# A change to a kernel

A Trainium2 kernel in raw Bass. Each change is traced through the code before it is run; then its result is given, and at the end why.

## The inputs

From the reference program:

~~~python
kernel_name = 'mk_gnn_resnorm_d1_gnn_r8_4b4870'
~~~

The reference program's inputs, by name, type and shape:

~~~text
x: float32 [6250, 128]
src: int32 [200000]
dst: int32 [200000]
edge_type_32: int32 [200000]
node_type_16: int32 [6250]
L0_gnn_Wk: float32 [2, 16, 128, 128]
L0_gnn_Wq: float32 [2, 16, 128, 128]
L0_gnn_Wv: float32 [2, 16, 128, 128]
L0_gnn_Wa: float32 [2, 16, 128, 128]
L0_gnn_Watt: float32 [2, 8, 32, 16, 16]
L0_gnn_Wmsg: float32 [2, 8, 32, 16, 16]
L0_gnn_pri: float32 [2, 8, 32]
L0_gnn_skip: float32 [2, 16]
L0_gnn_ln_g: float32 [2, 128]
L0_gnn_ln_b: float32 [2, 128]
L0_gnn_ff_w: float32 [128, 128]
L0_gnn_ff_b: float32 [128]
~~~

## The kernel

This version passes the check below. Parts that the changes do not touch are left out, as marked.

~~~python
from contextlib import ExitStack
import numpy as np
from dataclasses import dataclass
import concourse.bass as bass
from concourse import mybir
F32 = mybir.dt.float32
BF16 = mybir.dt.bfloat16
I32 = mybir.dt.int32
ALU = mybir.AluOpType
ACT = mybir.ActivationFunctionType
AX = mybir.AxisListType.X
ds = bass.ds
P = 128
N, E, D = 6250, 200000, 128
H, HS, NT, RT, L = 8, 16, 16, 32, 2
# ... lines 16 to 18 left out
CT = 16
QT = CT // 4
NCH = -(-E // (2 * CT * P)) * 2
ET = NCH * CT
EP = ET * P
# ... lines 24 to 28 left out
NG = ET // GT
REC = D + H
# ... lines 31 to 42 left out
EB = 7
NGP = NS // GP
LEAD = 2
XEARLY = 36
QDUMP = NPAD + P
TP = 16
RING = 3
ROWS = 32
UNITS = 8
BANKS = 3
NPC = RT // TP
AHEAD = 3
ONE = 1
BIG = 1.0e30
INF = 8
EPS = 1e-5
EDGES_AT = [min(3 * n, NK) for n in range(NS + 1)]
RANKS_AT = [(EB * b + EB - 1) // 3 + 2 for b in range(NK // EB)]
ROWS_AT = [max(RANKS_AT[-1] + 5 + GP * g // 2, GP * g + GP - 1) for g in range(NGP)]
X_AT = [min(XRING + n + 2 * max(0, min(n - NK // 3 - 1, 6)), NS) for n in range(NS + 1)]
assert NK % SG == 0 and NK % EB == 0 and SG * NT <= P and ET % GT == 0 and FULL == P - 1 and CT * H == P and NS % GP == 0
def program(nc, x, src, dst, etype, ntype, Wk, Wq, Wv, Wa, Watt, Wmsg, pri, skip, ln_g, ln_b, ff_w, ff_b, out):
    whole = ExitStack()
    def dram(name, shape, dt=F32):
        return nc.dram_tensor(name, shape, dt, kind="Internal").ap()
    rank_d = dram("rank_d", (EP,))
    start_d = dram("start_d", (EP + P,))
    row_d = dram("row_d", (EP,))
    dstf_d = dram("dstf_d", (EP,))
    edge_d = dram("edge_d", (ET, 2 * P))
    local_d = dram("local_d", (EP + 2 * CT * P,), BF16)
    first_d = dram("first_d", (ET,), I32)
    span_d = dram("span_d", (2, ET))
    base_d = dram("base_d", (ET,))
    slow_d = dram("slow_d", (NCH,), I32)
    cont_d = dram("cont_d", (ET,))
    single_d = dram("single_d", (ET,))
    info_d = dram("info_d", (SLOTS, INF))
    node_d = dram("node_d", (NPAD, INF))
    q_d = dram("q_d", (QDUMP + NPAD, D))
    table_d = dram("table_d", (N * RT, 2 * D))
    part_d = dram("part_d", (EP, REC))
    max_d = dram("max_d", (ET * H, 2))
    names = set()
    def unique(name):
        while name in names:
            name += "_"
        names.add(name)
        return name
    def sb(stack, name, shape, dt=F32):
        return stack.enter_context(nc.sbuf_tensor(unique(name), shape, dt))
    def ps(stack, name, shape, dt=F32):
        return stack.enter_context(nc.psum_tensor(unique(name), shape, dt))
    ident = sb(whole, "ident", [P, P])
    before = sb(whole, "before", [P, P])
    lane = sb(whole, "lane", [P, P])
    lane_bf = sb(whole, "lane_bf", [P, P], BF16)
    part = sb(whole, "part", [P, 1])
    spread = sb(whole, "spread", [CT, P])
    ones = sb(whole, "ones", [P, P])
    zero_bf = sb(whole, "zero_bf", [P, P], BF16)
    local_c = sb(whole, "local_c", [P, ET + CT])
    row_c = sb(whole, "row_c", [P, ET + 2 * CT], I32)
    first_r = sb(whole, "first_r", [1, ET + 2 * CT], I32)
    slow_r = sb(whole, "slow_r", [1, NCH + 2], I32)
    last_i = sb(whole, "last_i", [P, NG], I32)
    node_i = sb(whole, "node_i", [P, NS], I32)
    piece_i = sb(whole, "piece_i", [P, NS, NPC], I32)
    qrow_i = sb(whole, "qrow_i", [P, NS], I32)
    part_i = sb(whole, "part_i", [P, NS], I32)
    type_c = sb(whole, "type_c", [P, NS])
    busy_c = sb(whole, "busy_c", [P, NS])
    block_t = sb(whole, "block_t", [1, NB], I32)
    h_sb = sb(whole, "h_sb", [P, NS, D])
    sems = {}
    prep = ExitStack()
    keep = {*(f"t_piece{r}" for r in range(RING)), *(f"p3_x{r}" for r in range(XRING)), "p1_info", "b_got0", "b_got1", "b_inf0", "b_inf1", "c_last", "c_x"}
    keep |= {f"t_q{r}" for r in range(3)} | {f"{tag}_agg{b}" for tag in ("t", "f") for b in range(4)} | {"f_out"}
    keep |= {f"e_kv{b}{q}" for b in range(2) for q in range(4)}
    def sem(name, scope=None):
        if name not in sems:
            sems[name] = (scope or whole).enter_context(nc.semaphore(name))
        return sems[name]
    def clear(names):
        with nc.Block() as block:
            @block.gpsimd
            def _(pool):
                for name in names:
                    pool.sem_clear(sems[name])
    def prep_sem(name):
        return sem(name, whole if name in keep else prep)
    lay = ExitStack()
    w_buf = sb(lay, "w_buf", [P, SLOTS])
    mid = ExitStack()
    edge_w0 = sb(mid, "edge_w0", [P, 2, RT, ROWS])
    tile_f = sb(mid, "tile_f", [P, NK])
    tile_i = sb(mid, "tile_i", [P, NK], I32)
    dump_c = sb(mid, "dump_c", [P, NK])
    info = sb(mid, "info", [P, NK, INF])
    def load_w(eng, w_qkv, l, s):
        for i, w in enumerate((Wq, Wk, Wv)):
            eng.dma_start(w_qkv[:, :, i * D:(i + 1) * D], w[l].rearrange("t i o -> i t o")).then_inc(s, 16)
    def load_edge_w(eng, edge_w, l, s_zero, s):
        eng.wait_ge(s_zero, 1)
        for i, w in enumerate((Watt, Wmsg)):
            for h in range(H):
                rows = slice(h * HS, (h + 1) * HS)
                cols = slice(h * HS % ROWS, h * HS % ROWS + HS)
                eng.dma_start(edge_w[rows, i, :, cols], w[l, h].rearrange("t i o -> i t o")).then_inc(s, 16)
    def load_pri(eng, pri_c, l, s):
        for h in range(H):
            eng.dma_start(pri_c[h * HS:(h + 1) * HS, :], pri[l:l + 1, h, :].broadcast_to([HS, RT])).then_inc(s, 16)
    def scale_edge_w(dve, edge_w, pri_c, s):
        for q in range(NPC):
            ts = slice(q * TP, (q + 1) * TP)
            dve.scalar_tensor_tensor(edge_w[:, 0, ts], edge_w[:, 0, ts], HS ** -0.5,
                                     pri_c[:, ts].unsqueeze(2).broadcast_to([P, TP, ROWS]), ALU.mult, ALU.mult).then_inc(s, 1)
    def w_qkv_of(w_buf):
        return w_buf[:, 0:NT * 3 * D].rearrange("p (t c) -> p t c", t=NT)
    def gather_x(pool, to, k, s):
        pool.indirect_dma_start(out=to, out_offset=None, in_=x,
                                in_offset=bass.IndirectOffsetOnAxis(ap=node_i[:, k:k + 1], axis=0),
                                bounds_check=N - 1, oob_is_err=False).then_inc(s, 16)
# ... lines 166 to 178 left out
    s_part = sb(pre, "s_part", [P, 1])
    same = sb(pre, "same", [P, P])
    earlier = sb(pre, "earlier", [P, P])
# ... lines 182 to 226 left out
    rank_ps = ps(pre, "rank_ps", [P, 512])
    turn_ps = ps(pre, "turn_ps", [P, 2, 512])
    count_ps = ps(pre, "count_ps", [NK, 512])
    col_ps = ps(pre, "col_ps", [P, 512])
    pos_ps = ps(pre, "pos_ps", [P, 512])
    off_ps = ps(pre, "off_ps", [P, 512])
    block_ps = ps(pre, "block_ps", [P, 512])
# ... lines 234 to 236 left out
    with nc.Block() as block:
# ... lines 238 to 240 left out
        s_load, s_rank, s_rankp, s_out, s_fill, s_ew, s_w = (prep_sem("p2_" + n) for n in (
            "load", "rank", "rankp", "out", "fill", "ew", "w"))
        s_load2, s_ready, s_turn, s_turned, s_dve, s_pe, s_out2, s_span, s_fast, s_base, s_win = (prep_sem("p3_" + n) for n in (
            "load", "ready", "turn", "turned", "dve", "pe", "out", "span", "fast", "base", "win"))
        @block.gpsimd
        def _(pool):
            pool.iota(part_int[:, 0:1], [[0, 1]], base=0, channel_multiplier=1).then_inc(s_const, 1)
            for tile, pattern, step in ((lane, [[1, P]], 0), (part, [[0, 1]], 1), (t_lane, [[0, P // NT], [1, NT]], 0),
# ... lines 249 to 269 left out
        def _(sp):
            sp.wait_ge(s_tset, 1)
            for i in range(SG):
                n = min(SC, N - i * SC)
                sp.dma_start(types[i * NT:(i + 1) * NT, 0:n], ntype[i * SC:i * SC + n].rearrange("(a n) -> a n", a=1).broadcast_to([NT, n])
# ... lines 275 to 286 left out
            for array, tile in ((rank_d, rank2[:]), (row_d, row_f[:])):
                sp.dma_start(array.rearrange("(p c) -> p c", p=P), tile).then_inc(s_out, 16)
            sp.dma_start(start_d[0:EP].rearrange("(p c) -> p c", p=P), start[:]).then_inc(s_out, 16)
            sp.wait_ge(s_out, 64)
# ... lines 291 to 311 left out
            sp.dma_start(first_r[0:1, 0:ET], first_d.rearrange("(a b) -> a b", a=1)).then_inc(s_out2, 16)
            sp.wait_ge(s_win, 1)
# ... lines 314 to 317 left out
        def _(dve):
# ... lines 319 to 332 left out
            dve.tensor_scalar(ident[:], lane[:], part[:], None, ALU.is_equal)
            dve.tensor_scalar(before[:], lane[:], part[:], None, ALU.is_gt)
# ... lines 335 to 338 left out
            dve.tensor_copy(s_part[:], part_int[:, 2:3]).then_inc(s_sort, 1)
            dve.wait_ge(s_sort, 2)
            dve.tensor_scalar(same[:], t_lane[:], t_part[:], None, ALU.is_equal)
            dve.tensor_scalar(seg[:], lane[:, 0:SG], s_part[:], None, ALU.is_equal).then_inc(s_sort, 1)
            dve.wait_ge(s_sort, 3)
            dve.scalar_tensor_tensor(earlier[:], s_lane[:], s_part[:], same[:], ALU.is_gt, ALU.mult)
            dve.tensor_scalar(t_lane[0:NT, :], t_lane[0:NT, :], part[0:NT, :], None, ALU.is_gt)
            dve.wait_ge(s_types, 16 * SG)
            dve.tensor_scalar(is_type[:], types[:], t_part[0:SG * NT, :], None, ALU.is_equal).then_inc(s_sort, 1)
# ... lines 348 to 363 left out
            dve.tensor_scalar(passed[:], lane[0:NT, 0:NB], off[0:NT, 3:4], None, ALU.is_ge).then_inc(s_sort, 1)
# ... lines 365 to 371 left out
            dve.tensor_copy(lane_bf[:], lane[:])
            dve.tensor_scalar(spread[:], iota_hp[0:CT, :], part[0:CT, :], -BIG, ALU.is_equal, ALU.mult)
# ... lines 374 to 384 left out
            dve.memset(local_c[:, ET:], 0.0)
            dve.memset(row_c[:, ET:], 0)
            dve.memset(first_r[:, ET:], 0)
            dve.memset(slow_r[:, NCH:], 0).then_inc(s_rank, 1)
            dve.wait_ge(s_rankp, 1)
            dve.tensor_scalar(rank2[:], rank, rank_ps[:, 0:1], -1.0, ALU.add, ALU.add).then_inc(s_rank, 1)
# ... lines 391 to 394 left out
            dve.tensor_tensor(local_g[:], rank_g[:], rank_g[:, :, 0:1].broadcast_to([GT, NG, P]), ALU.subtract).then_inc(s_dve, 1)
# ... lines 396 to 399 left out
            dve.scalar_tensor_tensor(last_f[:], local_g[:, :, P - 1], float(ET), tile_g[:], ALU.mult, ALU.add)
            dve.tensor_scalar(high_i[:], dst_i[:], 7, None, ALU.logical_shift_right)
            dve.tensor_scalar(low_i[:], dst_i[:], P - 1, None, ALU.bitwise_and)
            dve.tensor_scalar(single_g[:], local_g[:, :, P - 1], 0.0, None, ALU.is_equal).then_inc(s_ready, 1)
# ... lines 404 to 408 left out
            dve.tensor_tensor(hot_high[:], lane[0:GT, 0:NK].unsqueeze(1).broadcast_to([GT, NG, NK]),
                              high[:].unsqueeze(2).broadcast_to([GT, NG, NK]), ALU.is_equal)
            dve.tensor_tensor(hot_low[:], lane[0:GT, :].unsqueeze(1).broadcast_to([GT, NG, P]),
                              low[:].unsqueeze(2).broadcast_to([GT, NG, P]), ALU.is_equal).then_inc(s_dve, 1)
            dve.wait_ge(s_span, 48)
            dve.tensor_tensor(move_c[:], span_c[:, 0, 0:1].broadcast_to([NCH, CT]), span_c[:, 0, :], ALU.subtract)
# ... lines 415 to 425 left out
            dve.tensor_scalar(tile_n[:], scan_g[:], rank_ps[0:NK, 1:2], -1.0, ALU.add, ALU.add).then_inc(s_dve, 1)
# ... lines 427 to 435 left out
            dve.tensor_tensor(window_bf[:], rank_g[:], base_g[:].unsqueeze(2).broadcast_to([GT, NG, P]), ALU.subtract).then_inc(s_win, 1)
        @block.scalar
        def _(act):
# ... lines 439 to 447 left out
            act.dma_start(dstf_d.rearrange("(p c) -> p c", p=P), dst_f[:, 1:EROW + 1]).then_inc(s_out, 16)
            act.dma_start(start_d[EP:EP + P].rearrange("(a b) -> a b", a=1), zero[0:1, 0:P]).then_inc(s_fill, 16)
            act.dma_start(local_d[EP:EP + 2 * CT * P].rearrange("(a b) -> a b", b=P), zero_bf[0:2 * CT, :]).then_inc(s_fill, 16)
            act.dma_start(q_d[0:QDUMP, :].rearrange("(k p) d -> p k d", p=P),
                          zero[:].unsqueeze(1).broadcast_to([P, QDUMP // P, D])).then_inc(s_fill, 16)
            act.wait_ge(s_rank, 5)
            for g in range(NG):
                act.wait_ge(s_turn, g + 1)
                act.copy(local_c[:, g * GT:(g + 1) * GT], turn_ps[:, g % 2, 0:GT])
                act.copy(row_c[:, g * GT:(g + 1) * GT], turn_ps[:, g % 2, GT:2 * GT]).then_inc(s_turned, 1)
# ... lines 458 to 462 left out
        def _(pe):
# ... lines 464 to 476 left out
            pe.matmul(rank_ps[:, 0:1], before[:], off[:, 3:4], start=True, stop=True).then_inc(s_rankp, 1)
# ... lines 478 to 490 left out
            pe.matmul(rank_ps[0:NK, 1:2], before[0:NK, 0:NK], scan_g[:, P - 1:P], start=True, stop=True).then_inc(s_pe, 1)
# ... lines 492 to 509 left out
    def by_type(pe, out, turned, w, types):
        for b, t in enumerate(types):
            last = pe.matmul(out, turned[:, b * P:(b + 1) * P], w[:, ds(t, 1), :].rearrange("p a c -> p (a c)"),
                             start=(b == 0), stop=(b == 1))
        return last
    class Update:
        def __init__(self, stack, tag, nd, ring, shared):
# ... lines 517 to 520 left out
            self.agg = sb(stack, tag + "_agg_s", [P, ring, GP, REC])
# ... lines 522 to 530 left out
            self.lin_ps = ps(stack, tag + "_lin_ps", [P, self.banks, 4, D])
            self.tra_ps = self.lin_ps[:, 0] if shared else ps(stack, tag + "_tra_ps", [P, 4, D])
            (self.s_zero, self.s_inv, self.s_norm, self.s_tra, self.s_hag_t, self.s_pa, self.s_tanh, self.s_gate, self.s_h, self.s_stats,
             self.s_mean, self.s_var, self.s_root, self.s_rstd, self.s_shift, self.s_normed, self.s_scaled, self.s_done) = (
                 sem(f"up_{n}") for n in ("zero", "inv", "norm", "tra", "hagt", "pa", "tanh", "gate", "h", "stats",
                                             "mean", "var", "root", "rstd", "shift", "normed", "scaled", "done"))
            self.s_agg = [sem(f"{tag}_agg{b}") for b in range(ring)]
# ... lines 538 to 549 left out
        def normalise(self, dve, g):
# ... lines 551 to 553 left out
            dve.tensor_scalar(self.inv[:, g % 2], self.agg[:, r, :, D:REC], 1e-30, None, ALU.max).then_inc(self.s_inv, 1)
# ... lines 555 to 557 left out
            dve.tensor_tensor(self.inv[:, g % 2], self.inv[:, g % 2], busy_c[:, ks].unsqueeze(2).broadcast_to([P, GP, H]), ALU.mult).then_inc(self.s_inv, 1)
# ... lines 559 to 561 left out
            dve.tensor_tensor(self.hag[:, g % 2].rearrange("p k (h d) -> p k h d", h=H),
                              self.agg[:, r, :, 0:D].rearrange("p k (h d) -> p k h d", h=H),
                              self.inv[:, g % 2].unsqueeze(3).broadcast_to([P, GP, H, HS]), ALU.mult).then_inc(self.s_norm, 1)
# ... lines 565 to 571 left out
        def copy_turned(self, act, g):
# ... lines 573 to 577 left out
            act.copy(self.hag_t[:, g % 2].rearrange("p k (b c) -> p (k b) c", c=3 * BS)[:, :, 0:BS],
# ... lines 579 to 626 left out
        def scale(self, dve, g):
            ks = slice(g * GP, (g + 1) * GP)
            gain, bias = (self.nd.scale[:, i, :].unsqueeze(1).broadcast_to([P, GP, D]) for i in range(2))
# ... lines 630 to 637 left out
    for l in range(L):
        st = ExitStack()
# ... lines 640 to 654 left out
        k_ps = ps(st, "k_ps", [P, BANKS, 512])
        v_ps = ps(st, "v_ps", [P, BANKS, 512])
        node_ps = ps(st, "node_ps", [P, 4, D])
        up = Update(st, "t", nd, 2, True) if l else None
        with nc.Block() as block:
            s_zero, s_ew, s_w, s_pri, s_trh, s_ht, s_qkv, s_qkvc, s_kvt, s_kvc, s_k, s_v, s_kc, s_vc = (
                sem("t_" + n) for n in ("ezero", "ew", "w", "pri", "trh", "ht", "qkv", "qkvc", "kvt", "kvc", "k", "v", "kc", "vc"))
            s_piece = [sem(f"t_piece{r}") for r in range(RING)]
            if not l:
                s_got, s_inf = ([sem(f"b_{n}{b}") for b in range(2)] for n in ("got", "inf"))
                s_fill, s_edge, s_node, s_rec, s_row = (sem("b_" + n) for n in ("fill", "edge", "node", "rec", "row"))
            s_q = [sem(f"t_q{r}") for r in range(3)]
# ... lines 667 to 756 left out
            def copy_h(act, n):
# ... lines 758 to 762 left out
                act.copy(blocks(h_t[:, n % 2, :]), node_ps[:, 0, :].rearrange("p (b c) -> p b c", c=BS)).then_inc(s_ht, 1)
# ... lines 764 to 768 left out
            def copy_qkv(act, n):
# ... lines 770 to 772 left out
                if l:
                    if n >= 3:
                        act.wait_ge(s_q[n % 3], q_landed[n % 3] + 16 * (n // 3))
                    act.copy(qkv_s[:, n % 3, :], node_ps[:, 1:4, :].rearrange("p a c -> p (a c)")).then_inc(s_qkvc, 1)
                else:
# ... lines 778 to 780 left out
                    act.copy(q_keep[:, n % QRING, :], node_ps[:, 1, :])
                    act.copy(qkv_s[:, n % 3, D:3 * D], node_ps[:, 2:4, :].rearrange("p a c -> p (a c)")).then_inc(s_qkvc, 1)
# ... lines 783 to 787 left out
            def copy_kv(act, n):
# ... lines 789 to 792 left out
                act.copy(kv_t[:, n % 2], node_ps[:, 0:2, :]).then_inc(s_kvc, 1)
# ... lines 794 to 835 left out
            def fill(eng, copy, a, n, i, bank, s, s_copied):
# ... lines 837 to 841 left out
                copy(piece[:, m % RING, :, a * D + rows.start:a * D + rows.stop],
                     bank[:, (n * UNITS + i) % BANKS, :].rearrange("p (t o) -> p t o", o=ROWS)).then_inc(s_copied, 1)
            def rank_nodes(dve, b):
                ks = slice(b * EB, (b + 1) * EB)
                dve.wait_ge(s_got[b % 2], 16 * EB * (b // 2 + 1))
                dve.tensor_tensor(edges[:, b % 2, :, 0, :], edges[:, b % 2, :, 0, :], info[:, ks, 0:1].broadcast_to([P, EB, P]), ALU.is_equal)
# ... lines 848 to 853 left out
            def place_nodes(dve):
                done = 3 * (NK // EB)
                dve.wait_ge(s_edge, done)
                dve.scalar_tensor_tensor(part_c[:], part_c[:], -float(ET), tile_f[:], ALU.mult, ALU.add)
# ... lines 858 to 861 left out
                dve.scalar_tensor_tensor(part_c[:], rank_c[:], float(ET), part_c[:], ALU.mult, ALU.add).then_inc(s_edge, 1)
# ... lines 863 to 918 left out
            def _(act):
                if up:
                    for g in range(LEAD):
                        up.copy_turned(act, g)
                        up.squash(act, g)
                        up.root(act, g)
                        up.norm(act, g)
                copy_h(act, 0)
                copy_qkv(act, 0)
                copy_kv(act, 0)
                for n in range(NS):
                    ahead, j = n // GP + LEAD, n % GP
                    for i in range(UNITS):
                        fill(act, act.copy, 1, n, i, v_ps, s_v, s_vc)
                        if n + 1 < NS:
                            if i == 1:
                                copy_h(act, n + 1)
                            if i == 3:
                                copy_qkv(act, n + 1)
                            if i == 5:
                                copy_kv(act, n + 1)
                        if up and ahead < NGP:
                            if i == 2 and j == 1:
                                up.copy_turned(act, ahead)
                            if i == 7 and j == 1:
                                up.squash(act, ahead)
                            if i == 5 and j == 2:
                                up.root(act, ahead)
                        if up and i == 2 and j == 0 and LEAD < ahead <= NGP:
                            up.norm(act, ahead - 1)
        st.close()
        if not l:
            mid.close()
        lay.close()
        if l:
            ends.close()
        ends = ExitStack()
        part_l = sb(ends, "part_l", [GT, NG, REC])
        s_last = sem("c_last")
        def gather_last(pool, g):
            pool.indirect_dma_start(out=part_l[:, g, :], out_offset=None, in_=part_d,
                                    in_offset=bass.IndirectOffsetOnAxis(ap=last_i[0:GT, g:g + 1], axis=0)).then_inc(s_last, 16)
        st = ExitStack()
        row_s = sb(st, "row_s", [P, 2, CT], I32)
        kv_e = sb(st, "kv_e", [P, 2, CT, 2 * D])
        q_w = sb(st, "q_w", [P, 2, CT, D])
        local_b = sb(st, "local_b", [P, 2, CT * P], BF16)
        flag = sb(st, "flag", [CT, 2, 2, P])
        of_rank = sb(st, "of_rank", [P, 2, CT, P])
        to_rank = sb(st, "to_rank", [P, 2, CT, P])
        kq = sb(st, "kq", [P, CT, D])
        score = sb(st, "score", [P, P])
        score_t = sb(st, "score_t", [P, P])
        run_max = sb(st, "run_max", [P, P])
        rank_max = sb(st, "rank_max", [P, P])
        below = sb(st, "below", [P, P])
        prob_t = sb(st, "prob_t", [P, P])
# ... lines 976 to 999 stand in the diff
            out_d = part_d.rearrange("(j c t) f -> c j t f", t=CT, j=P)
            ends_d = max_d.rearrange("(c p) k -> c p k", p=P)
            @block.gpsimd
            def _(pool):
                for s in (*s_turn, *s_used, *s_endsd, *s_out, *s_sumc, *(s for quarters in s_pv for s in quarters)):
                    pool.sem_inc(s, ONE)
                with pool.Fori(0, NCH // 2) as i:
                    for b in range(2):
                        pool.wait_ge(s_idx[b], i + 1)
                        pool.sem_inc(s_go[0], 1)
                        for t in range(CT):
                            if t % QT == 0:
                                pool.wait_ge(s_pv[b][t // QT], ONE + i)
                                if t == AHEAD * QT:
                                    pool.wait_ge(s_pv[1 - b][0], ONE + i + b)
                                pool.sem_inc(s_go[0], 1)
                            pool.indirect_dma_start(out=kv_e[:, b, t, :], out_offset=None, in_=table_d,
                                                    in_offset=bass.IndirectOffsetOnAxis(ap=row_s[:, b, t:t + 1], axis=0)
                                                    ).then_inc(s_kv[b][t // QT], 16)
                early = (NG - 1) * GT // CT
                for b in range(2):
                    pool.wait_ge(s_out[b], ONE + 16 * len(range(b, early, 2)))
                for g in range(NG - 1):
                    gather_last(pool, g)
            def kvs(eng, b, q, i):
                eng.wait_ge(s_kv[b][q], l * (NCH // 2 * 16 * QT) + (i + 1) * 16 * QT)
            def load_ranks(sp, c, b, i, first=False):
                if not first:
                    sp.wait_ge(s_qe[b], i * 4)
                sp.dma_start(local_b[:, b, :], loc_d[ds(c, 1), 0, :].broadcast_to([P, CT * P])).then_inc(s_loc[b], 16)
                slow = sp.value_load(slow_r[0:1, ds(c, 1)], min_val=0, max_val=1)
                with sp.If(slow == 0):
                    r = sp.value_load(first_r[0:1, ds(c * CT, 1)], min_val=0, max_val=NPAD)
                    sp.dma_start(q_w[:, b, 0, :], q_d[ds(r, P), :]).then_inc(s_q[b], 16)
                with sp.Else():
                    for t in range(CT):
                        r = sp.value_load(first_r[0:1, ds(c * CT + t, 1)], min_val=0, max_val=NPAD)
                        sp.dma_start(q_w[:, b, t, :], q_d[ds(r, P), :]).then_inc(s_win, 16)
                    sp.wait_ge(s_win, 16 * CT)
                    sp.sem_clear(s_win)
                    sp.sem_inc(s_q[b], 16)
            @block.sync
            def _(sp):
                for b in range(2):
                    load_ranks(sp, b, b, 0, first=True)
                with sp.Fori(0, NCH // 2) as i:
                    for b in range(2):
                        c = i * 2 + b
                        sp.wait_ge(s_turn[b], ONE + i)
                        sp.sem_inc(s_go[1], 1)
                        for d, rows in ((0, fwd_d), (1, rev_d)):
                            sp.dma_start(flag[:, b, d, :], rows[ds(c, 1), :, :].rearrange("a t e -> t (a e)")).then_inc(s_flag[b], 16)
                        load_ranks(sp, c + 2, b, i + 1)
                for b in range(2):
                    sp.wait_ge(s_q[b], (NCH // 2 + 1) * 16)
# ... lines 1055 to 1071 stand in the diff
                    place_edges(dve, 0, 0, 0, q)
                with dve.Fori(0, NCH // 2) as i:
                    for b in range(2):
                        c = i * 2 + b
                        for q in range(4):
                            ts = slice(q * QT, (q + 1) * QT)
                            dve.wait_ge(s_qe[b], i * 4 + q + 1)
                            kvs(dve, b, q, i)
                            dve.tensor_tensor(kq[:, ts], kv_e[:, b, ts, 0:D], qe_ps[:, q * QT * D:(q + 1) * QT * D].rearrange(
                                "p (t f) -> p t f", t=QT), ALU.mult).then_inc(s_kq[b], 1)
                            dve.wait_ge(s_kq[b], i * 4 + q + 1)
                            dve.tensor_reduce(score[:, q * QT * H:(q + 1) * QT * H], kq[:, ts].rearrange("p t (h d) -> p (t h) d", h=H),
                                              AX, ALU.add).then_inc(s_score[b], 1)
                            if q in (1, 2):
                                place_edges(dve, c + 1, 1 - b, i + b, 2 * q - 2)
                                place_edges(dve, c + 1, 1 - b, i + b, 2 * q - 1)
                        dve.wait_ge(s_turned[b], i + 1)
                        dve.tensor_tensor_scan(run_max[:], turn_ps[:, 1, :], score_t[:], -BIG, ALU.add, ALU.max).then_inc(s_scan[b], 1)
                        dve.wait_ge(s_scan[b], i * 2 + 1)
                        dve.tensor_tensor_scan(rank_max[:, ::-1], turn_ps[:, 2, ::-1], run_max[:, ::-1], -BIG, ALU.add, ALU.max
                                               ).then_inc(s_scan[b], 1)
                        dve.wait_ge(s_scan[b], i * 2 + 2)
                        dve.tensor_tensor(below[:], score_t[:], rank_max[:], ALU.subtract).then_inc(s_below[b], 1)
                        spread_ranks(dve, c + 2, b, i + 1)
                        dve.wait_ge(s_pcol[b], i + 1)
                        for q in range(4):
                            ts = slice(q * QT, (q + 1) * QT)
                            prob = turn_ps[:, 3, q * QT * H:(q + 1) * QT * H].rearrange("p (t h) -> p t h", t=QT)
                            dve.tensor_tensor(pv[:, b, ts, 0:D].rearrange("p t (h d) -> p t h d", h=H),
                                              kv_e[:, b, ts, D:2 * D].rearrange("p t (h d) -> p t h d", h=H),
                                              prob.unsqueeze(3).broadcast_to([P, QT, H, HS]),
                                              ALU.mult).then_inc(s_pv[b][q], 1)
            @block.scalar
            def _(act):
                for b in range(2):
                    act.copy(row_s[:, b, :], row_c[:, b * CT:(b + 1) * CT]).then_inc(s_idx[b], 1)
                if not l:
                    act.wait_ge(s_blank, 1)
                    for c in range((NG - 1) * GT // CT, NCH):
                        act.dma_start(out_d[c:c + 1, :, :, :].rearrange("a j t f -> j (a t) f"), sums[:, 1]).then_inc(s_filled, 16)
                    act.wait_ge(s_filled, 16 * (NCH - (NG - 1) * GT // CT))
                with act.Fori(0, NCH // 2) as i:
                    for b in range(2):
                        c = i * 2 + b
                        for q in range(4):
                            kvs(act, b, q, i)
                        act.copy(row_s[:, b, :], row_c[:, ds((c + 2) * CT, CT)]).then_inc(s_idx[b], 1)
                        act.wait_ge(s_turn[b], ONE + i + 1)
                        act.copy(score_t[:], turn_ps[:, 0, :]).then_inc(s_turned[b], 1)
                        act.wait_ge(s_below[b], i + 1)
                        act.activation(prob_t[:], below[:], ACT.Exp).then_inc(s_exp[b], 1)
                        act.wait_ge(s_endsd[b], ONE + i * 16)
                        act.copy(ends_max[:, b, :], rank_max[:, 0:P:P - 1]).then_inc(s_ends[b], 1)
                        act.wait_ge(s_ends[b], i + 1)
                        act.dma_start(ends_d[ds(c, 1), :, :].rearrange("a p k -> p (a k)"), ends_max[:, b, :]).then_inc(s_endsd[b], 16)
                        act.wait_ge(s_prob[b], i + 1)
                        act.wait_ge(s_used[b], ONE + i)
                        act.copy(pv[:, b, :, D:REC], turn_ps[:, 3, :].rearrange("p (t h) -> p t h", t=CT)).then_inc(s_pcol[b], 1)
                        act.wait_ge(s_out[b], ONE + i * 16)
# ... lines 1131 to 1144 stand in the diff
                    act.wait_ge(s_endsd[b], ONE + NCH // 2 * 16)
            def spread_q(pe, slow, b, q, i):
                for t in range(q * QT, (q + 1) * QT):
                    rows = q_w[:, b, 0, :] if t == 0 else q_w[:, b, ds(slow * t, 1), :].rearrange("p a f -> p (a f)")
                    last = pe.matmul(qe_ps[:, t * D:(t + 1) * D], of_rank[:, b, t, :], rows, start=True, stop=True)
                last.then_inc(s_qe[b], 1)
            @block.tensor
            def _(pe):
                slow = pe.value_load(slow_r[0:1, 0:1], min_val=0, max_val=1)
                pe.wait_ge(s_q[0], 16)
                pe.wait_ge(s_of[0], 4)
                for q in range(4):
                    spread_q(pe, slow, 0, q, 0)
                with pe.Fori(0, NCH // 2) as i:
                    for b in range(2):
                        c = i * 2 + b
                        slow = pe.value_load(slow_r[0:1, ds(c + 1, 1)], min_val=0, max_val=1)
                        pe.wait_ge(s_q[1 - b], (i + b + 1) * 16)
                        pe.wait_ge(s_of[1 - b], (i + b + 1) * 4)
                        for q in range(3):
                            pe.wait_ge(s_kq[b], i * 4 + q + 1)
                            spread_q(pe, slow, 1 - b, q, i + b)
                        pe.wait_ge(s_score[b], (i + 1) * 4)
                        pe.transpose(turn_ps[:, 0, :], score[:], ident[:])
                        pe.wait_ge(s_flag[b], (i + 1) * 32)
                        for d in range(2):
                            last = pe.matmul(turn_ps[:, 1 + d, :], spread[:], flag[:, b, d, :], start=True, stop=True)
                        last.then_inc(s_turn[b], 1)
                        spread_q(pe, slow, 1 - b, 3, i + b)
                        pe.wait_ge(s_exp[b], i + 1)
                        pe.transpose(turn_ps[:, 3, :], prob_t[:], ident[:]).then_inc(s_prob[b], 1)
                        pe.wait_ge(s_to[b], (i + 1) * 4)
# ... lines 1177 to 1187 stand in the diff
        nd = node_tiles(lay)
        st = ExitStack()
        part_f = sb(st, "part_f", [GT, NG, REC])
        part_m = sb(st, "part_m", [GT, NG, 2 * H])
        wide = w_buf[0:GT, 0:NG * 4 * D].rearrange("t (g j d) -> t g j d", g=NG, j=4)
        hot = sb(st, "hot", [P, NS, NT])
        cont_b = sb(st, "cont_b", [P, ET])
        through = sb(st, "through", [P, ET])
        into = sb(st, "into", [P, ET])
        turned = [sb(st, "tile_" + n, [P, ET]) for n in ("fo", "lo", "fs", "ls", "fm", "lm")]
        fo, lo, fs, ls, fm, lm = turned
        max_t = sb(st, "max_t", [P, ET + 1])
        out_t = sb(st, "out_t", [P, ET + 1])
        sum_t = sb(st, "sum_t", [P, ET + 1])
        tile_ps = ps(st, "tile_ps", [P, 2, 2, 512])
        back_ps = ps(st, "back_ps", [P, 2, 512])
        with nc.Block() as block:
            s_load, s_wide, s_turn, s_copy, s_v, s_exp, s_back, s_rec, s_out, s_w, s_skip, s_gate, s_x, s_zero = (
                sem("c_" + n) for n in ("load", "wide", "turn", "copy", "dve", "exp", "back", "rec", "out", "w", "skip", "gate", "x", "zero"))
            @block.gpsimd
            def _(pool):
                gather_last(pool, NG - 1)
                if l == L - 1:
                    pool.wait_ge(s_zero, 1)
                    pool.wait_ge(s_copy, NG)
                    for k in range(XEARLY):
                        gather_x(pool, w_buf[:, k * D:(k + 1) * D], k, s_x)
                    pool.wait_ge(s_x, 16 * XEARLY)
            first_rows = part_d[0:ET, :].rearrange("(g t) f -> t g f", t=GT)
            @block.sync
            def _(sp):
                sp.dma_start(nd.skip[:], skip[l:l + 1, :].broadcast_to([P, NT])).then_inc(s_skip, 16)
                sp.dma_start(part_f[:], first_rows).then_inc(s_load, 16)
                sp.dma_start(part_m[:], max_d.rearrange("(g t h) k -> t g (h k)", t=GT, h=H)).then_inc(s_load, 16)
                for tile, array in ((cont_b, cont_d), (through, single_d)):
                    sp.dma_start(tile[:], array.rearrange("(a n) -> a n", a=1).broadcast_to([P, ET])).then_inc(s_load, 16)
                sp.dma_start(nd.w_a[:], Wa[l].rearrange("t i o -> i t o")).then_inc(s_w, 16)
                for i, rows in enumerate((ln_g, ln_b)):
                    sp.dma_start(nd.scale[:, i, :], rows[l:l + 1, :].broadcast_to([P, D])).then_inc(s_w, 16)
                if l < L - 1:
                    sp.wait_ge(s_copy, NG)
                    load_w(sp, w_qkv_of(w_buf), l + 1, s_w)
                sp.wait_ge(s_rec, NG)
                sp.dma_start(first_rows, part_f[:]).then_inc(s_out, 16)
                sp.wait_ge(s_w, 16 * (6 if l < L - 1 else 3))
                sp.wait_ge(s_out, 16)
            @block.tensor
            def _(pe):
                pe.wait_ge(s_wide, 1)
                for g in range(NG):
                    if g >= 2:
                        pe.wait_ge(s_copy, g - 1)
                    for i, rows in enumerate((part_f[:, g, 0:D], part_l[:, g, 0:D], *(wide[:, g, j, :] for j in range(4)))):
                        last = pe.transpose(tile_ps[:, g % 2, i // 4, i % 4 * GT:(i % 4 + 1) * GT], rows, ident[0:GT, 0:GT])
                    last.then_inc(s_turn, 1)
                pe.wait_ge(s_v, 21)
                for g in range(NG):
# ... lines 1245 to 1250 left out
            def _(act):
                act.wait_ge(s_skip, 16)
                act.activation(nd.skip[:], nd.skip[:], ACT.Exp, scale=-1.0).then_inc(s_gate, 1)
                for g in range(NG):
                    act.wait_ge(s_turn, g + 1)
                    for i, row in enumerate(turned):
                        last = act.copy(row[:, g * GT:(g + 1) * GT], tile_ps[:, g % 2, i // 4, i % 4 * GT:(i % 4 + 1) * GT])
# ... lines 1258 to 1262 left out
            def _(dve):
                if l == L - 1:
                    dve.memset(w_buf[:], 0.0).then_inc(s_zero, 1)
                dve.tensor_tensor(hot[:], lane[:, 0:NT].unsqueeze(1).broadcast_to([P, NS, NT]),
                                  type_c[:].unsqueeze(2).broadcast_to([P, NS, NT]), ALU.is_equal)
# ... lines 1268 to 1272 left out
                dve.tensor_tensor(hot[:], hot[:], nd.skip[:].unsqueeze(1).broadcast_to([P, NS, NT]), ALU.mult).then_inc(s_gate, 1)
# ... lines 1274 to 1283 left out
                for g in range(NG):
                    for j, a in enumerate((part_f[:, g, D:REC], part_l[:, g, D:REC], pm[:, g, :, 0], pm[:, g, :, 1])):
                        last = dve.tensor_copy(wide[:, g, j, :].rearrange("t (h d) -> t h d", h=H),
                                               a.unsqueeze(2).broadcast_to([GT, H, HS]))
# ... lines 1288 to 1296 left out
                dve.tensor_tensor(h_sb[:], h_sb[:], nd.rest[:].unsqueeze(2).broadcast_to([P, NS, D]), ALU.mult)
# ... lines 1298 to 1302 left out
                dve.tensor_tensor(through[:], through[:], max_t[:, 0:ET], ALU.add).then_inc(s_v, 1)
                dve.wait_ge(s_v, 6)
                dve.tensor_tensor(through[:], through[:], max_t[:, 1:], ALU.subtract).then_inc(s_v, 1)
                dve.tensor_tensor(into[:], into[:], max_t[:, 0:ET], ALU.add).then_inc(s_v, 1)
# ... lines 1307 to 1319 left out
                dve.tensor_tensor(cont_b[:], into[:], sum_t[:, 0:ET], ALU.mult).then_inc(s_v, 1)
# ... lines 1321 to 1323 left out
                dve.tensor_tensor(into[:], into[:], out_t[:, 0:ET], ALU.mult).then_inc(s_v, 1)
# ... lines 1325 to 1327 left out
                for g in range(NG):
                    dve.wait_ge(s_back, g + 1)
                    dve.tensor_copy(part_f[:, g, 0:D], back_ps[0:GT, g % 2, 0:D])
                    dve.tensor_copy(part_f[:, g, D:REC], back_ps[0:GT, g % 2, D:2 * D:HS]).then_inc(s_rec, 1)
        st.close()
        clear([name for name in sems if name not in prep_sems | keep])
    st = ExitStack()
# ... lines 1335 to 1343 left out
    trh_ps = ps(st, "trh_ps", [P, 4, D])
    y_ps = ps(st, "y_ps", [P, 2, 4, D])
    with nc.Block() as block:
        s_w, s_trh, s_ht, s_y, s_sum, s_stats, s_mean, s_var, s_root, s_rstd, s_shift, s_normed = (
            sem("y_" + n) for n in ("w", "trh", "ht", "y", "sum", "stats", "mean", "var", "root", "rstd", "shift", "normed"))
        s_x, s_out = sem("c_x"), sem("f_out")
        @block.sync
        def _(sp):
            sp.dma_start(w_f[:], ff_w).then_inc(s_w, 16)
            sp.dma_start(b_f[:], ff_b.rearrange("(a d) -> a d", a=1).broadcast_to([P, D])).then_inc(s_w, 16)
            sp.wait_ge(s_w, 32)
        @block.gpsimd
        def _(pool):
            def store(g):
                pool.wait_ge(s_normed, g + 1)
                for k in range(g * GP, (g + 1) * GP):
                    pool.indirect_dma_start(out=out, out_offset=bass.IndirectOffsetOnAxis(ap=node_i[:, k:k + 1], axis=0),
                                            in_=x_s[:, k, :], in_offset=None, bounds_check=N - 1, oob_is_err=False).then_inc(s_out, 16)
# ... lines 1362 to 1370 left out
            pool.wait_ge(s_out, 16 * NS)
        @block.tensor
        def _(pe):
# ... lines 1374 to 1380 left out
            def multiply_h(g):
                pe.wait_ge(s_ht, g + 1)
                if g >= 2:
                    pe.wait_ge(s_sum, 2 * (g - 1) - 1)
# ... lines 1385 to 1408 left out
        def _(act):
            def copy_h(g):
# ... lines 1411 to 1413 left out
                act.copy(h_t[:, g % 2], trh_ps[:, 0:GP, :]).then_inc(s_ht, 1)
# ... lines 1415 to 1440 left out
        def _(dve):
            def sums(g):
# ... lines 1443 to 1446 left out
                dve.tensor_tensor(x_s[:, ks], y_ps[:, g % 2, 0:GP, :], x_s[:, ks], ALU.add).then_inc(s_sum, 1)
                dve.wait_ge(s_sum, 2 * g + 1)
                dve.tensor_tensor(x_s[:, ks], x_s[:, ks], b_f[:].unsqueeze(1).broadcast_to([P, GP, D]), ALU.add).then_inc(s_sum, 1)
                dve.wait_ge(s_sum, 2 * g + 2)
# ... lines 1451 to 1468 left out
            for i in range(NGP + 8):
# ... lines 1470 to 1479 left out
                if 0 <= i - 6 < NGP:
                    sums(i - 6)
    st.close()
    lay.close()
    ends.close()
    whole.close()
# ... lines 1486 to 1500 left out
~~~

## The check

Each version is built for the chip and then run in the instruction-level simulator with its race detector on. The run must end, and the outputs must be finite and agree with the reference within bounds. A version can fail by a data race, a semaphore race, a deadlock, NaN or inf, wrong values, a read of memory that it has not written, or a refusal by the build. The simulator fills memory that was never written with NaN and refuses most reads of bytes that still belong to an earlier tile.

## Change 1, to the kernel above

~~~diff
--- before.py
+++ after.py
@@ -976,24 +976,28 @@
         ends_max = sb(st, "ends_max", [P, 2, 2])
         pv = sb(st, "pv", [P, 2, CT, REC])
         sums = sb(st, "sums", [P, 2, CT, REC])
-        UB = 3
+        UB, SB = 3, 2
         batches = [(a, min(a + UB, CT)) for a in range(0, CT, UB)]
+        PER = len(batches) // SB
+        assert len(batches) % SB == 0
         qe_ps = ps(st, "qe_ps", [P, CT * D])
         turn_ps = ps(st, "turn_ps", [P, 4, P])
-        sum_ps = ps(st, "sum_ps", [P, 3, 512])
+        sum_ps = ps(st, "sum_ps", [P, SB, 512])
+        fixed_ps = ps(st, "fixed_ps", [P, 512])
+        lane_ps, part_ps = fixed_ps[:, 0:P], fixed_ps[:, P:P + 1]
         with nc.Block() as block:
             two = lambda n: [sem(f"e_{n}{b}") for b in range(2)]
             (s_idx, s_q, s_loc, s_flag, s_of, s_to, s_qe, s_kq, s_score, s_turn, s_turned, s_scan, s_below, s_exp,
              s_prob, s_pcol, s_used, s_ends, s_endsd, s_out, s_go) = (two(n) for n in (
                  "idx", "q", "loc", "flag", "of", "to", "qe", "kq", "score", "turn", "turned", "scan", "below",
                  "exp", "prob", "pcol", "used", "ends", "endsd", "out", "go"))
-            s_win = sem("e_win")
+            s_win, s_fixed = sem("e_win"), sem("e_fixed")
             if not l:
                 s_blank, s_filled = sem("e_blank"), sem("e_filled")
             s_kv = [[sem(f"e_kv{b}{q}") for q in range(4)] for b in range(2)]
             s_pv = [[sem(f"e_pv{b}{q}") for q in range(4)] for b in range(2)]
-            s_sum = [sem(f"e_sum{k}") for k in range(3)]
-            s_sumc = [sem(f"e_sumc{k}") for k in range(3)]
+            s_sum = [sem(f"e_sum{k}") for k in range(SB)]
+            s_sumc = [sem(f"e_sumc{k}") for k in range(SB)]
             fwd_d = start_d[0:EP].rearrange("(c t e) -> c t e", t=CT, e=P)
             rev_d = start_d[1:EP + 1].rearrange("(c t e) -> c t e", t=CT, e=P)
             loc_d = local_d.rearrange("(c a n) -> c a n", a=1, n=CT * P)
@@ -1055,17 +1059,21 @@
             def spread_ranks(dve, c, b, i):
                 dve.wait_ge(s_loc[b], (i + 1) * 16)
                 for q in range(4):
-                    dve.tensor_scalar(of_rank[:, b, q * QT:(q + 1) * QT, :].rearrange("p t e -> p (t e)"),
-                                      local_b[:, b, q * QT * P:(q + 1) * QT * P], part[:], None, ALU.is_equal).then_inc(s_of[b], 1)
+                    dve.tensor_tensor(of_rank[:, b, q * QT:(q + 1) * QT, :].rearrange("p t e -> p (t e)"),
+                                      local_b[:, b, q * QT * P:(q + 1) * QT * P], part_ps.broadcast_to([P, QT * P]), ALU.is_equal
+                                      ).then_inc(s_of[b], 1)
             def place_edges(dve, c, b, i, q):
                 dve.wait_ge(s_used[b], ONE + i)
-                dve.tensor_tensor(to_rank[:, b, q * QT:(q + 1) * QT], lane[:].unsqueeze(1).broadcast_to([P, QT, P]),
+                dve.tensor_tensor(to_rank[:, b, q * QT:(q + 1) * QT], lane_ps.unsqueeze(1).broadcast_to([P, QT, P]),
                                   local_c[:, ds(c * CT + q * QT, QT)].unsqueeze(2).broadcast_to([P, QT, P]), ALU.is_equal
                                   ).then_inc(s_to[b], 1)
             @block.vector
             def _(dve):
                 if not l:
                     dve.memset(sums[:, 1], 0.0).then_inc(s_blank, 1)
+                dve.tensor_copy(lane_ps, lane[:]).then_inc(s_fixed, 1)
+                dve.tensor_copy(part_ps, part[:]).then_inc(s_fixed, 1)
+                dve.wait_ge(s_fixed, 2)
                 for b in range(2):
                     spread_ranks(dve, b, b, 0)
                 for q in range(4):
@@ -1131,14 +1139,14 @@
                         for n, (t0, t1) in enumerate(batches):
                             if n == len(batches) - 1:
                                 act.wait_ge(s_used[b], ONE + i + 1)
-                            elif n % 3 == 2:
-                                act.wait_ge(s_sum[2], c + 1)
+                            elif n % SB == SB - 1:
+                                act.wait_ge(s_sum[SB - 1], c * (PER - 1) + n // SB + 1)
                             else:
-                                act.wait_ge(s_sum[n % 3], c * 2 + n // 3 + 1)
-                            last = act.copy(sums[:, b, t0:t1, :], sum_ps[:, n % 3, 0:(t1 - t0) * REC].rearrange("p (t f) -> p t f", f=REC)
-                                            ).then_inc(s_sumc[n % 3], 1)
-                        for k in range(3):
-                            act.wait_ge(s_sumc[k], ONE + c * 2 + 2)
+                                act.wait_ge(s_sum[n % SB], c * PER + n // SB + 1)
+                            last = act.copy(sums[:, b, t0:t1, :], sum_ps[:, n % SB, 0:(t1 - t0) * REC].rearrange("p (t f) -> p t f", f=REC)
+                                            ).then_inc(s_sumc[n % SB], 1)
+                        for k in range(SB):
+                            act.wait_ge(s_sumc[k], ONE + c * PER + PER)
                         act.dma_start(out_d[ds(c, 1), :, :, :].rearrange("a j t f -> j (a t) f"), sums[:, b]).then_inc(s_out[b], 16)
                 for b in range(2):
                     act.wait_ge(s_out[b], ONE + NCH // 2 * 16)
@@ -1177,11 +1185,11 @@
                         pe.wait_ge(s_pcol[b], i + 1)
                         for n, (t0, t1) in enumerate(batches):
                             pe.wait_ge(s_pv[b][(t1 - 1) // QT], ONE + i + 1)
-                            pe.wait_ge(s_sumc[n % 3], ONE + c * 2 + n // 3)
+                            pe.wait_ge(s_sumc[n % SB], ONE + c * PER + n // SB)
                             for t in range(t0, t1):
-                                last = pe.matmul(sum_ps[:, n % 3, (t - t0) * REC:(t - t0 + 1) * REC], to_rank[:, b, t, :],
+                                last = pe.matmul(sum_ps[:, n % SB, (t - t0) * REC:(t - t0 + 1) * REC], to_rank[:, b, t, :],
                                                  pv[:, b, t, :], start=True, stop=True)
-                            last.then_inc(s_sum[n % 3] if n < len(batches) - 1 else s_used[b], 1)
+                            last.then_inc(s_sum[n % SB] if n < len(batches) - 1 else s_used[b], 1)
         st.close()
         lay = ExitStack()
         w_buf = sb(lay, "w_buf", [P, SLOTS])
~~~

### Trace

**Step 1. The hunks, in order.**
- Hunk 1: `UB, SB = 3, 2`, `PER = len(batches) // SB` and an assert. `sum_ps` shrinks from three banks to `SB`; new `fixed_ps` [P, 512] is added with views `lane_ps` (columns 0..127) and `part_ps` (column 128). Semaphore `e_fixed` is new; `s_sum` and `s_sumc` have two entries each.
- Hunk 2: `spread_ranks` becomes a `tensor_tensor` reading `part_ps`. `place_edges` reads `lane_ps` instead of `lane`. Two copies on the Vector engine fill the views, followed by `dve.wait_ge(s_fixed, 2)`.
- Hunk 3: the Scalar engine's waits, bank indices and final waits for the sum batches use `SB` and `PER`.
- Hunk 4: the Tensor engine's waits, bank index and increments use the same.

**Step 2. Constants and PSUM space.** `batches` over CT = 16 with UB = 3 is (0,3), (3,6), (6,9), (9,12), (12,15), (15,16): six entries. The assert holds, 6 % 2 = 0, and PER = 3. In PSUM, `qe_ps` has 16 * 128 fp32 = 8192 bytes (4 banks), `turn_ps` 4 * 128 fp32 = 2048 bytes (1 bank), `sum_ps` 2 banks and `fixed_ps` 1 bank. That is 8 of 8. The preceding scope ends at `st.close()` before these are made, and the old set also took 4 + 1 + 3 = 8. It fits exactly. A batch occupies 3 * 136 = 408 fp32 columns, inside one 512-column bank.

**Step 3. Tensor engine side, chunk c = 0.** `*s_sumc` in the gpsimd prologue gives both entries ONE = 1.
- n = 0 waits `s_sumc[0]` >= 1 + 0 + 0 = 1 and writes bank 0; n = 1 waits `s_sumc[1]` >= 1 and writes bank 1.
- n = 2 waits `s_sumc[0]` >= 2, which needs copy 0 finished. n = 3 waits `s_sumc[1]` >= 2, copy 1. n = 4 and n = 5 wait for 3, copies 2 and 3.
- Increments: n = 0, 2, 4 raise `s_sum[0]` three times; n = 1, 3 raise `s_sum[1]` twice; n = 5 raises `s_used[0]`.

**Step 4. Scalar engine side, c = 0.** n = 0 is the else branch: `s_sum[0]` >= 0 * 3 + 0 + 1 = 1. n = 1 takes `n % SB == SB - 1`: `s_sum[1]` >= 0 * 2 + 0 + 1 = 1. n = 2 waits for 2 on entry 0, n = 3 for 2 on entry 1, n = 4 for 3 on entry 0. n = 5 is the last and waits `s_used[0]` >= 2, where 1 is the prologue's value and 1 is batch 5's. The entry that loses an increment to `s_used` is entry 1, and it is exactly the one counted with PER - 1 = 2.

**Step 5. Middle and last chunks.** NCH = 98. At c = 41, i = 20, b = 1: `s_sum[0]` starts from 123 and n = 0 waits for 41 * 3 + 1 = 124; `s_sum[1]` starts from 82 and n = 1 waits for 83, n = 3 for 84. The Tensor engine's n = 0 waits `s_sumc[0]` >= 1 + 123 = 124, meaning all 123 earlier copies of bank 0. Its n = 1 waits `s_sumc[1]` >= 124, which includes copy 5 of chunk 40. At c = 97, n = 4 waits `s_sum[0]` >= 291 + 2 + 1 = 294 = 98 * 3, the total raised. n = 3 waits for 194 + 2 = 196 = 98 * 2. The counts meet precisely.

**Step 6. Store of `sums`.** The final waits are `s_sumc[k]` >= ONE + c * 3 + 3 for k in 0, 1. After chunk c each bank has had 3(c + 1) copies, so each value is 1 + 3c + 3. Every copy of the chunk is complete before the DMA is issued.

**Step 7. Could two banks lock up where three did not?** The Tensor engine's n = 2 now needs copy 0 of the same chunk. Copy 0 comes after the probability-column copy and `act.wait_ge(s_out[b], ONE + i * 16)`, which is an earlier DMA of the same queue. The column copy needs `s_prob`, raised before the batches, and `s_used[b]` >= ONE + i, two chunks old. The Vector engine's `s_pv` needs `s_pcol` only, with `spread_ranks(dve, c + 2, ...)` before it waiting on `s_loc`. That load needs `s_qe` of quarters issued in the previous chunk for buffer b. Nothing ahead of copy 0 depends on batch 2, so no cycle closes.

**Step 8. Bank collision in `sum_ps`?** The Tensor engine writes a bank only after the Scalar engine's copy of it completes, and the copy follows the semaphore on the batch's last matmul. The Trainium skill's PSUM page states that matmuls complete in program order, so the last matmul's increment covers the batch. Each matmul is `start=True, stop=True` on its own columns with no later accumulation, so clearing the bank's bits harms no partial sum.

**Step 9. `fixed_ps`: who writes, who reads?** `dve.tensor_copy(lane_ps, lane[:])` writes columns 0..127 and `dve.tensor_copy(part_ps, part[:])` writes column 128, both fp32, the 4-byte form permitted into PSUM. Every read lies within columns 0..128. A same-engine read after write is not safe by queue order, but each copy increments `s_fixed`, and `dve.wait_ge(s_fixed, 2)` stands before the first `spread_ranks`. No other engine touches this bank in the block, which removes any collision. `lane` and `part` are in `whole` and were filled in the preparation block.

**Step 10. Operand legality.** `spread_ranks` takes `local_b` (SBUF, bf16) and `part_ps` broadcast to [P, 512] (PSUM, fp32); both sides have 512 elements and QT * P = 512. `place_edges` takes `lane_ps` from PSUM and `local_c` from SBUF. The PSUM page warns that two PSUM tensor inputs read the second as zeros; here each instruction has exactly one. The zero-step pattern is a read. Both inputs start at partition 0 and only one is in SBUF, so the quadrant hang cannot arise. `is_equal` compares the same numbers as before, since reads are converted to fp32 internally. The Trainium skill does not say that `tensor_tensor` inputs must share a dtype.

**Step 11. Layer 1 and semaphores.** `e_fixed` enters `sems`, is not in `keep`, and is created after preparation, so the clear at the end of a layer resets it to 0. Otherwise layer 1's wait for 2 would pass early; the `clear([...])` line settles that. Two semaphores go and one comes, so the total falls by one. `s_to` and `s_of` still get one increment per `tensor_tensor`.

**Step 12. Names.** `SB`, `PER`, `lane_ps` and `part_ps` become locals of `program`. The printed lines use none of them earlier; lines left out could not be checked.

**Step 13. Weighing.** No printed line gives a fault. The riskiest new access is the first read of `part_ps` in `spread_ranks`, closed by `dve.wait_ge(s_fixed, 2)`; next is reuse of the two sum banks, closed by `ONE + c * PER + n // SB`. A small doubt remains over the mixed bf16 and fp32 `tensor_tensor` at the build. The forecast is a pass.

Verdict before the run: it passes the check (chance of passing: 92 in 100).

### Result

The version passed the check. It also gave the right result on a Trainium2 chip.

## Why change 1 passed

A near version failed with a data race:

~~~text
PsumBankConflict: PSUM bank conflict (core 0): DVE READ(sum_ps) and the earlier Activation READ(sum_ps) both use PSUM bank 6, partitions 0-31, and nothing orders them: the earlier instruction is Activation instruction #770 and engine DVE is only synchronized with Activation instructions through #768.
Prior Instruction I-10693 : ACT TensorCopy wait:S[e_sum1]>=R[Activation_tmp_10688] out=[dt.float32@sums_set+1632:[[4352, 128], [1, 408]]] in=[dt.float32@sum_ps_set+512:[[1536, 128], [1, 408]]]  update:S[e_sumc1]++1
[cut]
~~~

From that version to this one (the hunks that bear on the fault; 4 others are left out):

~~~diff
--- before.py
+++ after.py
@@ -977,24 +977,26 @@
         pv = sb(st, "pv", [P, 2, CT, REC])
         sums = sb(st, "sums", [P, 2, CT, REC])
-        UB = 3
+        UB, SB = 3, 2
         batches = [(a, min(a + UB, CT)) for a in range(0, CT, UB)]
+        PER = len(batches) // SB
+        assert len(batches) % SB == 0
         qe_ps = ps(st, "qe_ps", [P, CT * D])
         turn_ps = ps(st, "turn_ps", [P, 4, P])
-        sum_ps = ps(st, "sum_ps", [P, 3, 512])
-        part_ps = sum_ps[:, 0, UB * REC:UB * REC + 1]
-        rank_ps = [sum_ps[:, 1 + b, UB * REC:UB * REC + CT] for b in range(2)]
+        sum_ps = ps(st, "sum_ps", [P, SB, 512])
+        fixed_ps = ps(st, "fixed_ps", [P, 512])
+        lane_ps, part_ps = fixed_ps[:, 0:P], fixed_ps[:, P:P + 1]
         with nc.Block() as block:
             two = lambda n: [sem(f"e_{n}{b}") for b in range(2)]
             (s_idx, s_q, s_loc, s_flag, s_of, s_to, s_qe, s_kq, s_score, s_turn, s_turned, s_scan, s_below, s_exp,
-             s_prob, s_pcol, s_used, s_ends, s_endsd, s_out, s_go, s_ranks) = (two(n) for n in (
+             s_prob, s_pcol, s_used, s_ends, s_endsd, s_out, s_go) = (two(n) for n in (
                  "idx", "q", "loc", "flag", "of", "to", "qe", "kq", "score", "turn", "turned", "scan", "below",
-                 "exp", "prob", "pcol", "used", "ends", "endsd", "out", "go", "ranks"))
-            s_win, s_part = sem("e_win"), sem("e_part")
+                 "exp", "prob", "pcol", "used", "ends", "endsd", "out", "go"))
+            s_win, s_fixed = sem("e_win"), sem("e_fixed")
             if not l:
                 s_blank, s_filled = sem("e_blank"), sem("e_filled")
             s_kv = [[sem(f"e_kv{b}{q}") for q in range(4)] for b in range(2)]
             s_pv = [[sem(f"e_pv{b}{q}") for q in range(4)] for b in range(2)]
-            s_sum = [sem(f"e_sum{k}") for k in range(3)]
-            s_sumc = [sem(f"e_sumc{k}") for k in range(3)]
+            s_sum = [sem(f"e_sum{k}") for k in range(SB)]
+            s_sumc = [sem(f"e_sumc{k}") for k in range(SB)]
             fwd_d = start_d[0:EP].rearrange("(c t e) -> c t e", t=CT, e=P)
             rev_d = start_d[1:EP + 1].rearrange("(c t e) -> c t e", t=CT, e=P)
@@ -1061,9 +1063,8 @@
                                       local_b[:, b, q * QT * P:(q + 1) * QT * P], part_ps.broadcast_to([P, QT * P]), ALU.is_equal
                                       ).then_inc(s_of[b], 1)
-            def place_edges(dve, b, i, q):
+            def place_edges(dve, c, b, i, q):
                 dve.wait_ge(s_used[b], ONE + i)
-                dve.wait_ge(s_ranks[b], i + 1)
-                dve.tensor_tensor(to_rank[:, b, q * QT:(q + 1) * QT], lane[:].unsqueeze(1).broadcast_to([P, QT, P]),
-                                  rank_ps[b][:, q * QT:(q + 1) * QT].unsqueeze(2).broadcast_to([P, QT, P]), ALU.is_equal
+                dve.tensor_tensor(to_rank[:, b, q * QT:(q + 1) * QT], lane_ps.unsqueeze(1).broadcast_to([P, QT, P]),
+                                  local_c[:, ds(c * CT + q * QT, QT)].unsqueeze(2).broadcast_to([P, QT, P]), ALU.is_equal
                                   ).then_inc(s_to[b], 1)
             @block.vector
@@ -1071,10 +1072,11 @@
                 if not l:
                     dve.memset(sums[:, 1], 0.0).then_inc(s_blank, 1)
-                dve.tensor_copy(part_ps, part[:]).then_inc(s_part, 1)
-                dve.wait_ge(s_part, 1)
+                dve.tensor_copy(lane_ps, lane[:]).then_inc(s_fixed, 1)
+                dve.tensor_copy(part_ps, part[:]).then_inc(s_fixed, 1)
+                dve.wait_ge(s_fixed, 2)
                 for b in range(2):
                     spread_ranks(dve, b, b, 0)
                 for q in range(4):
-                    place_edges(dve, 0, 0, q)
+                    place_edges(dve, 0, 0, 0, q)
                 with dve.Fori(0, NCH // 2) as i:
                     for b in range(2):
@@ -1112,5 +1114,4 @@
                 for b in range(2):
                     act.copy(row_s[:, b, :], row_c[:, b * CT:(b + 1) * CT]).then_inc(s_idx[b], 1)
-                    act.copy(rank_ps[b], local_c[:, b * CT:(b + 1) * CT]).then_inc(s_ranks[b], 1)
                 if not l:
                     act.wait_ge(s_blank, 1)
@@ -1124,6 +1125,4 @@
                             kvs(act, b, q, i)
                         act.copy(row_s[:, b, :], row_c[:, ds((c + 2) * CT, CT)]).then_inc(s_idx[b], 1)
-                        act.wait_ge(s_to[b], (i + 1) * 4)
-                        act.copy(rank_ps[b], local_c[:, ds((c + 2) * CT, CT)]).then_inc(s_ranks[b], 1)
                         act.wait_ge(s_turn[b], ONE + i + 1)
                         act.copy(score_t[:], turn_ps[:, 0, :]).then_inc(s_turned[b], 1)
~~~

The fragile place is where the values read by the Vector engine live in PSUM. `spread_ranks` reads `part_ps` and `place_edges` reads `lane_ps`, the latter while the Scalar engine can still drain sum batches. Here both are views of `fixed_ps`, a bank that only the Vector engine touches in the printed block. `dve.wait_ge(s_fixed, 2)` orders their one filling before every read.

The near version put `part_ps` and `rank_ps` in unused columns of the three `sum_ps` banks. `qe_ps` takes banks 0 to 3 and `turn_ps` bank 4, so bank 6 is `sum_ps[:, 1]`, which holds `rank_ps[0]`. The message names an Activation copy of 408 columns waiting on `e_sum1`, and a Vector read of `sum_ps` in bank 6; the only Vector read of that bank in the printed lines is the one of `rank_ps[0]` in `place_edges`. That read waited on `s_used` and `s_ranks`, neither of which follows that sum copy.

Disjoint columns and two reads do not help. The PSUM page states that any two engines in one bank and quadrant at once collide, reads included; the message applies this.

The bank for `fixed_ps` comes from cutting the sums to two: 4 + 1 + 2 + 1 = 8. The reused banks stay ordered by `ONE + c * PER + n // SB` and the matching Scalar waits, whose totals at c = 97 are 294 and 196.

The trace in hindsight. The forecast was right. Step 9 decided it: "No other engine touches this bank in the block". Steps 3 to 6 recount correctly: PER = 3, 123 earlier copies of bank 0 at c = 41, and final waits of 294 and 196. Step 2's eight banks also recount. Step 12 rested on left-out lines, and step 11 partly on `prep_sems`, whose definition is not printed. The result settles the doubt in steps 10 and 13 over a bf16 and an fp32 input in one `tensor_tensor`: the build took it, and the chip run was right.

To carry over. When constants are moved into PSUM, give them a bank that no other engine reads or writes meanwhile, or order every access by bank and quadrant; spare columns of a shared bank are not separate. When banks are cut to make room, recount the waits of the shortened ring.
